# A change to a kernel

A Trainium2 kernel in raw Bass. Each change is traced through the code before it is run; then its result is given, and at the end why.

## The inputs

From the reference program:

~~~python
kernel_name = 'mk_perceiver_d1_seqx_r2_53ed5f'
~~~

The reference program's inputs, by name, type and shape:

~~~text
x: float32 [8, 64, 512]
ctx_1024: float32 [8, 1601, 512]
L0_xattn_Wq: float32 [512, 512]
L0_xattn_bq: float32 [512]
L0_xattn_Wk: float32 [512, 512]
L0_xattn_bk: float32 [512]
L0_xattn_Wv: float32 [512, 512]
L0_xattn_bv: float32 [512]
L0_xattn_Wo: float32 [512, 512]
L0_xattn_bo: float32 [512]
L0_attn_Wl: float32 [512, 512]
L0_attn_Wr: float32 [512, 512]
L0_attn_att_l: float32 [1, 64]
L0_attn_att_r: float32 [1, 64]
L0_attn_Wf: float32 [512, 512]
L0_attn_ln_gamma: float32 [512]
L0_attn_ln_beta: float32 [512]
L0_ffn_router_w: float32 [8, 512]
L0_ffn_router_b: float32 [8]
L0_ffn_w1: float32 [8, 4096, 512]
L0_ffn_b1: float32 [8, 4096]
L0_ffn_w2: float32 [8, 512, 2048]
L0_ffn_b2: float32 [8, 512]
~~~

## The kernel

This version passes the check below. Parts that the changes do not touch are left out, as marked.

~~~python
import concourse.bass as bass
from concourse import mybir
from contextlib import ExitStack
F32 = mybir.dt.float32
I32 = mybir.dt.int32
U32 = mybir.dt.uint32
ALU = mybir.AluOpType
ACT = mybir.ActivationFunctionType
AX = mybir.AxisListType
P = 128
B, S, D = 8, 64, 512
KEYS = 1601
TOK = B * S
T = TOK // P
KD = D // P
JF = KEYS // P
REST = KEYS - JF * P
J = JF + 1
H, HD = 8, 64
E, FF = 8, 2048
M2 = FF // P
W = 64
CH_MAX = 2 * TOK // W + E
PAIRS = B // 2
NC = (KEYS + 511) // 512
NCOLS = [min(512, KEYS - n * 512) for n in range(NC)]
PIECES = 4
SCALE = 1.0 / float(D / 16) ** 0.5
EPS = 1e-5
LOWEST = -3.0e38
class Order:
    def __init__(self, eng, sem, base=0):
        self.eng, self.sem, self.base, self.n = eng, sem, base, 0
    def step(self, ins):
        self.n += 1
        ins.then_inc(self.sem, 1)
        return self.n
    def settle(self, n=None):
        self.eng.wait_ge(self.sem, self.base + (self.n if n is None else n))
    def link(self, ins):
        self.step(ins)
        self.settle()
def perceiver_layer(nc, x, ctx_in, ctxT_in_, wq, bq, wk, bk, wv, bv, wo, bo, wl, wr, att_l, att_r, wf, gamma, beta,
                    rw, rb, w1, b1, w2, b2, out):
    es = ExitStack()
    def sem(name):
        return es.enter_context(nc.semaphore(name))
# ... lines 48 to 54 stand in the diff
        base_i = es.enter_context(nc.sbuf_tensor("base_i", [P, E + 1], I32))
        dest_i = es.enter_context(nc.sbuf_tensor("dest_i", [P, 2, T], I32))
        rows_in = nc.dram_tensor("rows_in", [(CH_MAX + 2) * W, D], F32, kind="Internal").ap()
        rows_out = nc.dram_tensor("rows_out", [(CH_MAX + 2) * W, D], F32, kind="Internal").ap()
        def area(start, *shape):
# ... lines 60 to 66 stand in the diff
            names = "abcd"[:len(shape)]
            return v.rearrange(f"p ({' '.join(names)}) -> p {' '.join(names)}",
                               **dict(zip(names[1:], shape[1:])))
        W1A, W2A, W1B = 0, NW1, NW1 + NW2
        w1buf = [area(W1A, PIECES, 2, KD, 512), area(W1B, PIECES, 2, KD, 512)]
        w2buf = area(W2A, M2, D)
        NT = 2 * KD * KEYS
# ... lines 74 to 141 stand in the diff
        cnt, chs, basef = take(E), take(E), take(E + 1)
        cmp7, cmp9 = take(E, 7), take(E + 1, E)
        endC = at
        at = shared
        b1_s = [take(PIECES, 512) for _ in range(2)]
        cols = take(D)
        b2_s = [cols[0:W, :], take(D)[0:W, :]]
        yrow = cols[W:P, :]
        xg = take(D)[0:W, :]
        xgT = take(KD, W)
        glu = [xn[:, 2, :], take(512)]
# ... lines 153 to 189 stand in the diff
        zero_ok, filled = sem("zero_ok"), sem("filled")
        scattered = sem("scattered")
        w1_in = [[sem(f"w1_in{i}_{n}") for n in range(PIECES)] for i in range(2)]
        w2_in = [sem(f"w2_in{n}") for n in range(2)]
        bias_in = [sem(f"bias_in{i}") for i in range(2)]
# ... lines 195 to 200 left out
        passed = {e.engine: sem(f"passed_{n}") for n, e in (("pe", nc.tensor), ("pool", nc.gpsimd), ("dve", nc.vector))}
        block = es.enter_context(nc.Block())
        def hold(eng, sem_, value):
            eng.wait_ge(sem_, value)
            eng.sem_inc(passed[eng.engine], 1)
        def chunk_range(eng, e):
            lo = eng.value_load(base_i[0:1, bass.ds(e, 1)], min_val=0, max_val=CH_MAX - 1)
            hi = eng.value_load(base_i[0:1, bass.ds(e + 1, 1)], min_val=1, max_val=CH_MAX)
            return lo, hi
# ... lines 210 to 216 stand in the diff
                o_ = n * 2 * KD * 512
                w_ = 2 * KD * NCOLS[n]
                sp.dma_start(ctxT[n].rearrange("p a k c -> p (a k c)"),
                             ctxT_in_[bass.ds(i, 1), :, o_:o_ + w_].rearrange("o p c -> (o p) c")).then_inc(ctxT_in[n], 16)
            def load_rows(i):
                for a_ in range(2):
                    rows = ctx_in[bass.ds(i * 2 + a_, 1), :, :].rearrange("o k d -> (o k) d")
                    sp.dma_start(ctx[a_][:, 0:JF, :],
                                 rows[0:JF * P, :].rearrange("(p j) d -> p j d", j=JF)).then_inc(ctx_in_s, 16)
# ... lines 226 to 234 stand in the diff
                    sp.wait_ge(sc_done, i * NC + (n + 1 - NC))
                    load_turned(i, n)
                sp.wait_ge(av_done, i)
                load_rows(i)
            def load_biases(e, r):
                for a_ in range(2):
                    sp.dma_start(b1_s[r][a_ * W:(a_ + 1) * W, :, :].rearrange("p q c -> p (q c)"),
                                 b1[bass.ds(e, 1), a_, :].rearrange("o c -> (o c)").partition_broadcast(W)).then_inc(bias_in[r], 16)
                sp.dma_start(b2_s[r], b2[bass.ds(e, 1), :].rearrange("o c -> (o c)").partition_broadcast(W)).then_inc(bias_in[r], 16)
# ... lines 244 to 248 left out
            def load_down(e):
                for n in range(2):
                    sp.dma_start(w2buf[:, n * (M2 // 2):(n + 1) * (M2 // 2), :].rearrange("p m d -> p (m d)"),
                                 w2[bass.ds(e, 1), :, n * (NW2 // 2):(n + 1) * (NW2 // 2)].rearrange("o p c -> (o p) c"))\
                      .then_inc(w2_in[n], 16)
            sp.wait_ge(av_done, PAIRS)
# ... lines 255 to 266 stand in the diff
                    _, hi = chunk_range(sp, ep * 2 + r)
                    sp.wait_ge(down_done, hi)
                    load_down(ep * 2 + (r + 1))
                    sp.wait_ge(yrow_ok, hi)
                    load_biases(ep * 2 + (r + 2), r)
                    load_weights(ep * 2 + (r + 2), r)
            _, hi = chunk_range(sp, E - 2)
            sp.wait_ge(down_done, hi)
# ... lines 275 to 280 left out
        def _(pool):
# ... lines 282 to 301 left out
            o.link(g.affine_select(out=place, in_=place, compare_op=ALU.not_equal, fill=1.0, base=-S,
                                   pattern=[[-1, S]], channel_multiplier=1))
            for i in range(2):
# ... lines 305 to 344 stand in the diff
            for k in range(2):
                for t in range(T):
                    pool.indirect_dma_start(
                        out=rows_in, out_offset=bass.IndirectOffsetOnAxis(ap=dest_i[:, k, t:t + 1].bitcast(U32), axis=0),
                        in_=xn[:, t, :], in_offset=None).then_inc(scattered, 16)
            pool.wait_ge(gate_ok, 1)
            pool.wait_ge(scattered, 16 * 2 * T)
# ... lines 352 to 363 left out
            for t in range(T):
                for k in range(2):
                    pool.indirect_dma_start(
                        out=got[:, k, t, :], out_offset=None, in_=rows_out,
                        in_offset=bass.IndirectOffsetOnAxis(ap=dest_i[:, k, t:t + 1].bitcast(U32), axis=0)).then_inc(got_in[t], 16)
        @block.scalar
        def _(act):
            a = nc.scalar
            for dst, src in ((bq_s, bq), (bk_s, bk), (bv_s, bv)):
                act.dma_start(dst, src).then_inc(small_in, 16)
            act.dma_start(rw_s, rw).then_inc(small_in, 16)
            act.dma_start(bo_s, bo.partition_broadcast(P)).then_inc(wide_in, 16)
# ... lines 376 to 381 stand in the diff
                             ACT.Copy).then_inc(xnT_ok, 1)
            act.wait_ge(small_in, 16 * 7)
            for m in range(KD):
                act.wait_ge(q_done, m + 1)
                a.activation(qT[:, m, :], bank[(0, 1, 6, 7)[m]][:, :], ACT.Identity,
                             bias=bq_s[:, m:m + 1]).then_inc(qT_ok, 1)
            for m in range(KD):
                act.wait_ge(qk_done, m + 1)
# ... lines 390 to 433 stand in the diff
                for u in range(2):
                    act.wait_ge(lin_ok, c * 2 + (u + 1))
                    a.activation(glu[u], glu[u], ACT.Silu).then_inc(silu_ok, 1)
                    act.wait_ge(hidt_done, c * 2 + (u + 1))
                    a.activation(hidT[:, u, :, :], bank[5 + u][:, :].rearrange("p (c n) -> p c n", c=4),
                                 ACT.Copy).then_inc(hidT_ok, 1)
        @block.tensor
        def _(pe):
            mm = nc.tensor.matmul
            def tr(dst, src, n=P):
                return nc.tensor.transpose(dst, src, ident[0:n, 0:n])
            def blocks(dst, lhs, rhs):
                for k in range(KD):
                    ins = mm(dst, lhs(k), rhs(k), start=(k == 0), stop=(k == KD - 1))
                return ins
            pe.wait_ge(const_ok, 1)
            for t in range(T):
                pe.wait_ge(xn_ok, t + 1)
                for k in range(KD):
                    ins = tr(bank[2 + t][:, k * P:(k + 1) * P], xn[:, t, k * P:(k + 1) * P])
# ... lines 454 to 462 left out
                    .then_inc(qk_done, 1)
            for t in range(T):
                ins = blocks(bank[0][:, t:t + 1], lambda k: qT[:, k, t * P:(t + 1) * P], lambda k: bk_s[:, k:k + 1])
# ... lines 466 to 558 stand in the diff
                mm(bank[5][:, t * E:(t + 1) * E], below, both[:, t, :], start=True, stop=(t == 0))
                for u in range(t):
                    mm(bank[5][:, t * E:(t + 1) * E], ones, both[:, u, :], start=False, stop=(u == t - 1))
            for t in range(T):
                ins = mm(bank[5][:, T * E:(T + 1) * E], ones, both[:, t, :], start=(t == 0), stop=(t == T - 1))
            ins.then_inc(rank_done, 1)
            def turn_rows(n):
                hold(pe, xg_in, n)
                for k in range(KD):
                    ins = tr(bank[7][:, k * W:(k + 1) * W], xg[:, k * P:(k + 1) * P], W)
                ins.then_inc(xgt_done, 1)
            def up(r, q):
                for k in range(KD):
                    for a_ in range(2):
                        ins = mm(bank[q][a_ * W:(a_ + 1) * W, :], xgT[:, k, :], w1buf[r][:, q, a_, k, :],
# ... lines 574 to 607 left out
                            down(1, n)
        @block.vector
# ... lines 610 to 711 stand in the diff
            o.link(v.tensor_tensor(lg, bank[4][:, 0:T * E].rearrange("p (t e) -> p t e", t=T), wideT(rb_s), ALU.add))
            def pick(src, best, hot):
# ... lines 714 to 775 left out
def kernel(**inputs):
# ... lines 777 to 785 left out
    b1 = a["L0_ffn_b1"].reshape(E, 2, 2, 2, 512)
# ... lines 787 to 810 left out
    ins, args = {}, []
    for name, arr in arrays.items():
        arr = np.ascontiguousarray(arr)
        ins[f"in_{name}"] = arr
        args.append(nc.dram_tensor(f"in_{name}", arr.shape, mybir.dt.from_np(arr.dtype), kind="ExternalInput").ap())
    args.append(nc.dram_tensor("out", (TOK, D), F32, kind="ExternalOutput").ap())
# ... lines 817 to 819 left out
~~~

## The check

Each version is built for the chip and then run in the instruction-level simulator with its race detector on. The run must end, and the outputs must be finite and agree with the reference within bounds. A version can fail by a data race, a semaphore race, a deadlock, NaN or inf, wrong values, a read of memory that it has not written, or a refusal by the build. The simulator fills memory that was never written with NaN and refuses most reads of bytes that still belong to an earlier tile.

## Change 1, to the kernel above

~~~diff
--- before.py
+++ after.py
@@ -48,7 +48,7 @@
     with es:
         NW1 = M2 * 2 * KD * P
         NW2 = M2 * D
-        NARENA = 53100
+        NARENA = 53184
         arena = es.enter_context(nc.sbuf_tensor("arena", [P, NARENA], F32))
         psum = es.enter_context(nc.psum_tensor("psum", [P, 8 * 512], F32))
         bank = [psum[:, i * 512:(i + 1) * 512] for i in range(8)]
@@ -60,7 +60,7 @@
             n = 1
             for s in shape:
                 n *= s
-            assert start + n <= NARENA
+            assert start + n <= NARENA, start + n
             v = arena[:, start:start + n]
             if len(shape) == 1:
                 return v
@@ -74,68 +74,54 @@
         NCTX = J * D
         ctxT = [area(n * 2 * KD * 512, 2, KD, NCOLS[n]) for n in range(NC)]
         ctx = [area(NT + i * NCTX, J, D) for i in range(2)]
-        at = NT
-        wq_s = area(at, KD, D)
-        wk_s = area(at + KD * D, KD, D)
-        xnT = area(at + 2 * KD * D, KD, TOK)
-        qT = area(at + 3 * KD * D, KD, TOK)
-        NB = KD * D
-        att_tmp = area(W1B, 4, 512)
-        assert NT + 2 * NCTX <= W1B + 2048
-        at = W1B + 2048
-        wv_s, wo_s, wl_s, wr_s, wf_s = (area(at + i * NB, KD, D) for i in range(5))
-        aT = area(at + 5 * NB, KD, TOK)
-        qkT = area(at + 6 * NB, KD, TOK)
-        vT = qkT
-        hT = aT
-        fr = wv_s.rearrange("p k d -> p (k d)").rearrange("p (t d) -> p t d", t=T)
-        hsT = vT
-        xT = hT
-        assert 7 * NB + 2048 <= NW1
-        at = W1B + NW1
+        at = NT + 2 * NCTX
         def take(*shape):
             nonlocal at
-            v = area(at, *shape)
             n = 1
-            for s in shape:
-                n *= s
+            for d_ in shape:
+                n *= d_
             at += n
-            return v
+            return area(at - n, *shape)
+        wv_s, wo_s, wl_s, wr_s, wf_s = (take(KD, D) for _ in range(5))
+        wq_s, wk_s, xnT, qT = wl_s, wr_s, wf_s, wo_s
+        qkT = take(KD, TOK)
+        x2T = qkT
+        pr = take(KEYS)
+        bo_s = pr[:, 0:D]
+        ao = take(D)
+        place = take(S)
+        same = take(P)
+        zeros = take(P)
+        assert at <= W1B + NW1, at
+        at = W1B + NW1
         xres = take(T, D)
         xn = take(T, D)
-        h_nat = xn
         ident = take(P)
-        ones = take(P)
-        same = take(P)
-        below = take(P)
-        place = take(S)
-        bq_s, bk_s, bv_s = take(KD), take(KD), take(KD)
-        iota = take(E)
-        over = take(7)
-        tri = take(E + 1, E)
-        rb_s = take(E)
-        rw_s = take(KD, E)
-        attl_s, attr_s = take(HD), take(HD)
-        stats, mv, rstd = take(T, 6), take(T, 2), take(T)
-        half = take(1)
         gate = take(2, T)
         shared = at
-        pr = take(KEYS)
-        prT = take(J, P)
+        gamma_s, beta_s = take(D), take(D)
         qp = take(KD, P)
-        ao = take(D)
+        v_nat, vT, h_nat, hT, fr, att_p = take(D), take(KD, P), take(D), take(KD, P), take(D), take(D)
+        wide = [take(D) for _ in range(2)]
+        yn, hsT = v_nat, vT
+        aT = hT
+        ones = take(P)
+        below = take(P)
+        bq_s, bk_s, bv_s = take(KD), take(KD), take(KD)
+        iota, over, tri = take(E), take(7), take(E + 1, E)
+        rb_s, rw_s = take(E), take(KD, E)
+        attl_s, attr_s = take(HD), take(HD)
+        stats, mv, rstd, half = take(T, 6), take(T, 2), take(T), take(1)
         bkq = take(T)
         bkq1, mx, mxr, nb, den, rec = (take(1) for _ in range(6))
-        bo_s = take(D)
-        zeros = take(D)
+        sl, sr, slm, srx = take(H), take(H), take(H), take(2)
+        lg = take(T, E)
+        over_prT = at
+        prT = take(J, P)
         endB = at
-        at = shared
-        lk = [take(D) for _ in range(2)]
-        spread = [take(2, H, S) for _ in range(1)][0]
-        gamma_s, beta_s = take(D), take(D)
-        sl, sr, slm, srx = take(T, H), take(T, H), take(T, H), take(2)
-        mxl = take(P)
-        lg, eq, cand, oh1, oh2, lg2, both, rank = (take(T, E) for _ in range(8))
+        at = over_prT
+        mxl = wide[0][:, 0:P]
+        eq, cand, oh1, oh2, lg2, both, rank = (take(T, E) for _ in range(7))
         top = take(2, T)
         idx, ew, wsum = take(T), take(T), take(T)
         dst_f = take(2, T)
@@ -153,37 +139,36 @@
         hid = [xn[:, 3, :], take(512)]
         hidT = xn[:, 0:2, :].rearrange("p u (c n) -> p u c n", c=4)
         endD = at
-        print("SBUF floats", endB, endC, endD)
         assert max(endB, endC, endD) <= NARENA, (endB, endC, endD)
         got = area(W1A, 2, T, D)
-        x_in = sem("x_in")
+        x_in = [sem(f"x_in{t}") for t in range(T)]
         wqk_in = sem("wqk_in")
         small_in = sem("small_in")
-        wide_in = sem("wide_in")
+        wide_in, gb_in = sem("bo_in"), sem("gamma_beta_in")
         ctxT_in = [sem(f"ctxT_in{n}") for n in range(NC)]
         ctx_in_s = sem("ctx_in")
         wc_in = sem("wc_in")
         const_ok = sem("const_ok")
         p_order, v_order, a_order = sem("p_order"), sem("v_order"), sem("a_order")
-        rstd_ok = sem("rstd_ok")
-        var_ok = sem("var_ok")
-        xn_ok = sem("xn_ok")
-        xb_ok = sem("xb_ok")
+        var_ok = [sem(f"var{n}_ok") for n in range(4)]
+        rstd_ok = [sem(f"rstd{n}_ok") for n in range(4)]
+        xn_ok, xb_ok = sem("xn_ok"), sem("xb_ok")
         xt_done, xnT_ok = sem("xt_done"), sem("xnT_ok")
         q_done, qT_ok = sem("q_done"), sem("qT_ok")
         qk_done, qkT_ok = sem("qk_done"), sem("qkT_ok")
         bkq_done, bkq_ok = sem("bkq_done"), sem("bkq_ok")
         qp_ok, sc_done, row_order, nb_ok, exp_ok = sem("qp_ok"), sem("sc_done"), sem("row_order"), sem("nb_ok"), sem("exp_ok")
-        prt_done, prt_act, prt_dve = sem("prt_done"), sem("prt_act"), sem("prt_dve")
+        prt_done, prT_ok = sem("prt_done"), sem("prT_ok")
         av_done, rec_ok, ao_ok, at_done, aT_ok = sem("av_done"), sem("rec_ok"), sem("ao_ok"), sem("at_done"), sem("aT_ok")
-        v_done, vT_ok = sem("v_done"), sem("vT_ok")
+        v_done, v_ok, vt_done, vT_ok = sem("v_done"), sem("v_ok"), sem("vt_done"), sem("vT_ok")
         o_done, x1_ok = sem("o_done"), sem("x1_ok")
         h_ok, ht_done, hT_ok = sem("h_ok"), sem("ht_done"), sem("hT_ok")
-        f_done, fr_ok = sem("f_done"), sem("fr_ok")
-        srs_ok, srT_done, mxl_ok, srm_done = sem("srs_ok"), sem("srT_done"), sem("mxl_ok"), sem("srm_done")
+        fl_done, fr_done, fr_ok = sem("fl_done"), sem("fr_done"), sem("fr_ok")
+        side_order, sr_ok, srT_done, mxl_ok, srm_done = sem("side_order"), sem("sr_ok"), sem("srT_done"), sem("mxl_ok"), sem("srm_done")
         spread_ok, st_done, arg_ok, pexp_ok = sem("spread_ok"), sem("st_done"), sem("arg_ok"), sem("pexp_ok")
         pden_done, pn_ok, hs_done, hsT_ok = sem("pden_done"), sem("pn_ok"), sem("hs_done"), sem("hsT_ok")
-        wf_done, yn_ok, x2_ok = sem("wf_done"), sem("yn_ok"), sem("x2_ok")
+        wf_done, yn_ok, g_order, x2_ok = sem("wf_done"), sem("yn_ok"), sem("g_order"), sem("x2_ok")
+        n_order = sem("n_order")
         xn2_ok, x2t_done, xT_ok = sem("xn2_ok"), sem("x2t_done"), sem("xT_ok")
         lg_done, top_ok, ew_ok, hot_ok, rank_done = sem("lg_done"), sem("top_ok"), sem("ew_ok"), sem("hot_ok"), sem("rank_done")
         base_ok, dest_ok, gate_ok = sem("base_ok"), sem("dest_ok"), sem("gate_ok")
@@ -210,7 +195,7 @@
         @block.sync
         def _(sp):
             for t in range(T):
-                sp.dma_start(xres[:, t, :], x[t * P:(t + 1) * P, :]).then_inc(x_in, 16)
+                sp.dma_start(xres[:, t, :], x[t * P:(t + 1) * P, :]).then_inc(x_in[t], 16)
             sp.dma_start(wq_s, wq).then_inc(wqk_in, 16)
             sp.dma_start(wk_s, wk).then_inc(wqk_in, 16)
             def load_turned(i, n):
@@ -226,9 +211,10 @@
                     sp.dma_start(ctx[a_][0:REST, JF, :], rows[JF * P:KEYS, :]).then_inc(ctx_in_s, 16)
             for n in range(NC):
                 load_turned(0, n)
+            load_rows(0)
+            sp.dma_start(wv_s, wv).then_inc(wc_in, 16)
             sp.wait_ge(bkq_done, 1)
-            load_rows(0)
-            for src, dst in ((wv, wv_s), (wo, wo_s), (wl, wl_s), (wr, wr_s), (wf, wf_s)):
+            for src, dst in ((wo, wo_s), (wl, wl_s), (wr, wr_s), (wf, wf_s)):
                 sp.dma_start(dst, src).then_inc(wc_in, 16)
             with sp.Fori(1, PAIRS) as i:
                 for n in range(NC):
@@ -255,12 +241,7 @@
             load_weights(0, 0)
             load_down(0)
             sp.wait_ge(lg_done, T)
-            sp.wait_ge(pn_ok, T)
             load_weights(1, 1)
-            sp.wait_ge(gate_ok, 1)
-            sp.wait_ge(scattered, 16 * 2 * T)
-            load_biases(0, 0)
-            load_biases(1, 1)
             sp.wait_ge(base_ok, 1)
             with sp.Fori(0, E // 2 - 1) as ep:
                 for r in range(2):
@@ -305,40 +286,47 @@
                 o.link(g.memset(same[i * S:(i + 1) * S, i * S:(i + 1) * S], 1.0))
             for e in range(1, E + 1):
                 o.link(g.memset(tri[:, e, 0:e], 1.0))
-            o.settle()
             g.memset(zeros, 0.0).then_inc(const_ok, 1)
-            pool.wait_ge(const_ok, 1)
-            for n in range((CH_MAX + 2) * W // P):
-                pool.dma_start(rows_in[n * P:(n + 1) * P, :], zeros).then_inc(filled, 16)
-                pool.dma_start(rows_out[n * P:(n + 1) * P, :], zeros).then_inc(filled, 16)
-            def layer_rstd(n):
-                pool.wait_ge(var_ok, n + 1)
-                g.tensor_tensor(rstd[:, n % T:n % T + 1], mv[:, n % T, 1:2], half, ALU.pow).then_inc(rstd_ok, 1)
+            def layer_rstd(kind, n, col):
+                pool.wait_ge(var_ok[kind], n + 1)
+                g.tensor_tensor(rstd[:, col:col + 1], mv[:, col, 1:2], half, ALU.pow).then_inc(rstd_ok[kind], 1)
             for n in range(T):
-                layer_rstd(n)
+                layer_rstd(0, n, n)
             pool.wait_ge(wide_in, 16)
             for t in range(T):
                 pool.wait_ge(xn_ok, t + 1)
                 g.tensor_tensor(xres[:, t, :], xres[:, t, :], bo_s, ALU.add).then_inc(xb_ok, 1)
             def queries(i):
                 g.tensor_copy(qp, qkT[:, :, bass.ds(i * P, P)]).then_inc(qp_ok, 1)
+            def tile_rows(ap, t):
+                return ap[:, bass.ds(t, 1), :].rearrange("p o d -> p (o d)")
+            def tile_c(t, more):
+                layer_rstd(1, t, 1)
+                if more:
+                    pool.wait_ge(sc_done, t * NC + 2 * NC)
+                    queries(t + 2)
+                layer_rstd(2, t, 2)
+                og = Order(pool, g_order, t * 2)
+                pool.wait_ge(yn_ok, t + 1)
+                og.link(g.tensor_tensor(yn, yn, gamma_s, ALU.mult))
+                og.link(g.tensor_tensor(yn, yn, beta_s, ALU.add))
+                rows = tile_rows(xres, t)
+                g.tensor_tensor(rows, rows, yn, ALU.add).then_inc(x2_ok, 1)
+                layer_rstd(3, t, 3)
             pool.wait_ge(qkT_ok, KD)
             queries(0)
-            with pool.Fori(1, PAIRS) as i:
-                pool.wait_ge(sc_done, i * NC)
-                queries(i)
-            for n in range(T, 3 * T):
-                layer_rstd(n)
-            for t in range(T):
-                pool.wait_ge(yn_ok, t + 1)
-                if t == 0:
-                    pool.wait_ge(wide_in, 48)
-                buf = xn[:, t, :]
-                o.link(g.tensor_tensor(buf, buf, gamma_s, ALU.mult))
-                o.link(g.tensor_tensor(buf, buf, beta_s, ALU.add))
-                g.tensor_tensor(xres[:, t, :], xres[:, t, :], buf, ALU.add).then_inc(x2_ok, 1)
-            for n in range(3 * T, 4 * T):
-                layer_rstd(n)
+            pool.wait_ge(sc_done, NC)
+            queries(1)
+            pool.wait_ge(gb_in, 32)
+            with pool.Fori(0, PAIRS - 2) as t:
+                tile_c(t, True)
+            tile_c(PAIRS - 2, False)
+            pool.wait_ge(const_ok, 1)
+            wide_zeros = zeros.unsqueeze(1).to_broadcast([P, KD, P])
+            for n in range((CH_MAX + 2) * W // P):
+                for table in (rows_in, rows_out):
+                    pool.dma_start(table[n * P:(n + 1) * P, :].rearrange("p (k c) -> p k c", k=KD), wide_zeros).then_inc(filled, 16)
+            tile_c(PAIRS - 1, False)
             pool.wait_ge(filled, 32 * ((CH_MAX + 2) * W // P))
             pool.wait_ge(dest_ok, 1)
             pool.wait_ge(xn2_ok, T)
@@ -376,6 +364,8 @@
             act.dma_start(rb_s, rb.partition_broadcast(P)).then_inc(small_in, 16)
             act.dma_start(attl_s, att_l.partition_broadcast(P)).then_inc(small_in, 16)
             act.dma_start(attr_s, att_r.partition_broadcast(P)).then_inc(small_in, 16)
+            act.dma_start(gamma_s, gamma.partition_broadcast(P)).then_inc(gb_in, 16)
+            act.dma_start(beta_s, beta.partition_broadcast(P)).then_inc(gb_in, 16)
             for t in range(T):
                 act.wait_ge(xt_done, t + 1)
                 a.activation(xnT[:, :, t * P:(t + 1) * P], bank[2 + t][:, :].rearrange("p (k c) -> p k c", k=KD),
@@ -390,44 +380,62 @@
                 a.activation(qkT[:, m, :], bank[2 + m][:, :], ACT.Copy).then_inc(qkT_ok, 1)
             act.wait_ge(bkq_done, 1)
             a.activation(bkq, bank[0][:, 0:T], ACT.Copy).then_inc(bkq_ok, 1)
-            with act.Fori(0, PAIRS) as i:
+            def wide_exp(i):
                 act.wait_ge(nb_ok, i + 1)
                 a.activation(pr, psum[:, 0:KEYS], ACT.Exp, bias=nb, scale=SCALE, accum_out=den).then_inc(exp_ok, 1)
-                for n in (0, 2):
+            def turned_exps(i):
+                for n in range(NC):
                     act.wait_ge(prt_done, i * NC + (n + 1))
-                    a.activation(prT[:, 4 * n:4 * n + 4, :], bank[4][:, :].rearrange("p (j c) -> p j c", j=4),
-                                 ACT.Copy).then_inc(prt_act, 1)
-                act.wait_ge(at_done, i + 1)
-                a.activation(aT[:, :, bass.ds(i * P, P)], bank[7][:, :].rearrange("p (k c) -> p k c", k=KD),
-                             ACT.Copy).then_inc(aT_ok, 1)
-            act.wait_ge(aT_ok, PAIRS)
-            act.dma_start(gamma_s, gamma.partition_broadcast(P)).then_inc(wide_in, 16)
-            act.dma_start(beta_s, beta.partition_broadcast(P)).then_inc(wide_in, 16)
-            for m in range(KD):
-                act.wait_ge(v_done, m + 1)
-                a.activation(vT[:, m, :], bank[m][:, :], ACT.Identity, bias=bv_s[:, m:m + 1]).then_inc(vT_ok, 1)
-            for t in range(T):
-                act.wait_ge(ht_done, t + 1)
-                a.activation(hT[:, :, t * P:(t + 1) * P], bank[t][:, :].rearrange("p (k c) -> p k c", k=KD),
-                             ACT.Copy).then_inc(hT_ok, 1)
-            for t in range(T):
-                act.wait_ge(f_done, 2 * t + 2)
-                a.activation(fr[:, t, :], bank[t][:, :], ACT.Copy).then_inc(fr_ok, 1)
-            for t in range(T):
+                    if n < NC - 1:
+                        ins = a.activation(prT[:, 4 * n:4 * n + 4, :], bank[n].rearrange("p (j c) -> p j c", j=4), ACT.Copy)
+                    else:
+                        ins = a.activation(prT[0:REST, JF, :], bank[n][0:REST, 0:P], ACT.Copy)
+                    ins.then_inc(prT_ok, 1)
+            def turned(dst, src, done, n, ok):
+                act.wait_ge(done, n)
+                a.activation(dst, src.rearrange("p (k c) -> p k c", k=KD), ACT.Copy).then_inc(ok, 1)
+            def values(t):
+                act.wait_ge(v_done, t + 1)
+                a.activation(v_nat, bank[5], ACT.Copy).then_inc(v_ok, 1)
+                act.wait_ge(vt_done, t + 1)
+                for k in range(KD):
+                    ins = a.activation(vT[:, k, :], bank[6][:, k * P:(k + 1) * P], ACT.Identity, bias=bv_s[:, k:k + 1])
+                ins.then_inc(vT_ok, 1)
+                turned(hT, bank[5], ht_done, t + 1, hT_ok)
+            def right_side(t):
+                act.wait_ge(fr_done, t + 1)
+                a.activation(fr, bank[7], ACT.Copy).then_inc(fr_ok, 1)
+            def heads(t):
                 act.wait_ge(arg_ok, t + 1)
-                a.activation(att_tmp[:, t, :], att_tmp[:, t, :], ACT.Exp).then_inc(pexp_ok, 1)
-            for t in range(T):
-                for b2_ in range(2):
-                    act.wait_ge(hs_done, 2 * t + b2_ + 1)
-                    a.activation(hsT[:, :, t * P + b2_ * S:t * P + (b2_ + 1) * S],
-                                 bank[4 + 2 * (t % 2) + b2_][:, 0:KD * S].rearrange("p (k c) -> p k c", k=KD),
-                                 ACT.Copy).then_inc(hsT_ok, 1)
-            for t in range(T):
-                act.wait_ge(x2t_done, t + 1)
-                a.activation(xT[:, :, t * P:(t + 1) * P], bank[t][:, :].rearrange("p (k c) -> p k c", k=KD),
-                             ACT.Copy).then_inc(xT_ok, 1)
+                a.activation(att_p, att_p, ACT.Exp).then_inc(pexp_ok, 1)
+                act.wait_ge(hs_done, t + 1)
+                for b_ in range(2):
+                    ins = a.activation(hsT[:, :, b_ * S:(b_ + 1) * S], bank[6 + b_][:, 0:KD * S].rearrange("p (k c) -> p k c", k=KD), ACT.Copy)
+                ins.then_inc(hsT_ok, 1)
+            wide_exp(0)
+            turned_exps(0)
+            turned(aT, bank[0], at_done, 1, aT_ok)
+            with act.Fori(1, PAIRS) as i:
+                values(i - 1)
+                wide_exp(i)
+                right_side(i - 1)
+                turned_exps(i)
+                heads(i - 1)
+                turned(aT, bank[0], at_done, i + 1, aT_ok)
+            values(PAIRS - 1)
+            right_side(PAIRS - 1)
+            heads(PAIRS - 1)
+            for t in range(T):
+                turned(x2T[:, :, t * P:(t + 1) * P], bank[(0, 1, 2, 3)[t]], x2t_done, t + 1, xT_ok)
             act.wait_ge(top_ok, 1)
             a.activation(ew, ew, ACT.Exp).then_inc(ew_ok, 1)
+            act.wait_ge(gate_ok, 1)
+            act.wait_ge(scattered, 16 * 2 * T)
+            for e in range(2):
+                for a_ in range(2):
+                    act.dma_start(b1_s[e][a_ * W:(a_ + 1) * W, :, :].rearrange("p q c -> p (q c)"),
+                                  b1[e, a_, :].partition_broadcast(W)).then_inc(bias_in[e], 16)
+                act.dma_start(b2_s[e], b2[e, :].partition_broadcast(W)).then_inc(bias_in[e], 16)
             act.wait_ge(base_ok, 1)
             total = act.value_load(base_i[0:1, E:E + 1], min_val=1, max_val=CH_MAX)
             with act.Fori(0, total) as c:
@@ -466,93 +474,109 @@
             ins.then_inc(bkq_done, 1)
             pe.wait_ge(qkT_ok, KD)
             pe.wait_ge(bkq_ok, 1)
-            with pe.Fori(0, PAIRS) as i:
-                hold(pe, qp_ok, i + 1)
-                for n in range(NC):
-                    hold(pe, ctxT_in[n], i * 16 + 16)
-                    for k in range(KD):
-                        for a_ in range(2):
-                            ins = mm(psum[a_ * S:(a_ + 1) * S, n * 512:n * 512 + NCOLS[n]], qp[:, k, a_ * S:(a_ + 1) * S],
-                                     ctxT[n][:, a_, k, :], start=(k == 0), stop=(k == KD - 1))
-                    ins.then_inc(sc_done, 1)
+            def scores(i, n):
+                hold(pe, ctxT_in[n], i * 16 + 16)
+                for k in range(KD):
+                    for a_ in range(2):
+                        ins = mm(psum[a_ * S:(a_ + 1) * S, n * 512:n * 512 + NCOLS[n]], qp[:, k, a_ * S:(a_ + 1) * S],
+                                 ctxT[n][:, a_, k, :], start=(k == 0), stop=(k == KD - 1))
+                ins.then_inc(sc_done, 1)
+            def turn_exps(i):
                 hold(pe, exp_ok, i + 1)
                 for n in range(NC):
-                    if n >= 2:
-                        hold(pe, (prt_act, prt_dve)[n % 2], i * 2 + 1)
                     for j in range(4 * n, min(4 * n + 4, J)):
                         w_ = REST if j == JF else P
-                        ins = tr(bank[4 + n % 2][0:w_, (j % 4) * P:(j % 4 + 1) * P], pr[:, j * P:j * P + w_])
+                        ins = tr(bank[n][0:w_, (j % 4) * P:(j % 4 + 1) * P], pr[:, j * P:j * P + w_])
                     ins.then_inc(prt_done, 1)
-                hold(pe, ctx_in_s, i * 64 + 64)
-                for j in range(J):
+            def weigh(i, js):
+                for j in js:
+                    if j == 0:
+                        hold(pe, ctx_in_s, i * 64 + 64)
                     if j % 4 == 0:
-                        n = j // 4
-                        hold(pe, (prt_act, prt_dve)[n % 2], i * 2 + (n // 2 + 1))
+                        hold(pe, prT_ok, i * NC + (j // 4 + 1))
                     w_ = REST if j == JF else P
                     for a_ in range(2):
-                        ins = mm(bank[6][a_ * S:(a_ + 1) * S, :], prT[0:w_, j, a_ * S:(a_ + 1) * S], ctx[a_][0:w_, j, :],
+                        ins = mm(bank[4][a_ * S:(a_ + 1) * S, :], prT[0:w_, j, a_ * S:(a_ + 1) * S], ctx[a_][0:w_, j, :],
                                  start=(j == 0), stop=(j == J - 1))
-                ins.then_inc(av_done, 1)
-                hold(pe, ao_ok, i + 1)
+                    if j == J - 1:
+                        ins.then_inc(av_done, 1)
+            def turn(dst, src, ok, n, done):
+                hold(pe, ok, n)
                 for k in range(KD):
-                    ins = tr(bank[7][:, k * P:(k + 1) * P], ao[:, k * P:(k + 1) * P])
-                ins.then_inc(at_done, 1)
-            pe.wait_ge(aT_ok, PAIRS)
+                    ins = tr(dst[:, k * P:(k + 1) * P], src[:, k * P:(k + 1) * P])
+                ins.then_inc(done, 1)
+            def project(dst, lhsT, w_, ok, n, done):
+                hold(pe, ok, n)
+                blocks(dst, lambda k: lhsT[:, k, :], lambda k: w_[:, k, :]).then_inc(done, 1)
+            def step_bc(i, b, c):
+                t = i - 1
+                if b:
+                    hold(pe, qp_ok, i + 1)
+                    scores(i, 0)
+                if c:
+                    project(bank[5], aT, wv_s, aT_ok, t + 1, v_done)
+                if b:
+                    scores(i, 1)
+                if c:
+                    turn(bank[6], v_nat, v_ok, t + 1, vt_done)
+                if b:
+                    scores(i, 2)
+                if c:
+                    project(bank[7], vT, wo_s, vT_ok, t + 1, o_done)
+                if b:
+                    scores(i, 3)
+                if c:
+                    turn(bank[5], h_nat, h_ok, t + 1, ht_done)
+                    project(bank[6], hT, wl_s, hT_ok, t + 1, fl_done)
+                    blocks(bank[7], lambda k: hT[:, k, :], lambda k: wr_s[:, k, :]).then_inc(fr_done, 1)
+                if b:
+                    turn_exps(i)
+                if c:
+                    hold(pe, sr_ok, t + 1)
+                    tr(bank[5][0:H, 0:P], sr).then_inc(srT_done, 1)
+                if b:
+                    weigh(i, range(0, 2))
+                if c:
+                    hold(pe, mxl_ok, t + 1)
+                    mm(bank[5][:, 256:256 + H], mxl[0:H, :], ident[0:H, 0:H], start=True, stop=True).then_inc(srm_done, 1)
+                if b:
+                    weigh(i, range(2, 5))
+                if c:
+                    hold(pe, spread_ok, t + 1)
+                    for n in range(2):
+                        ins = mm(bank[6 + n], same, wide[n], start=True, stop=True)
+                    ins.then_inc(st_done, 1)
+                if b:
+                    weigh(i, range(5, 8))
+                if c:
+                    hold(pe, pexp_ok, t + 1)
+                    mm(bank[5], same, att_p, start=True, stop=True).then_inc(pden_done, 1)
+                if b:
+                    weigh(i, range(8, 10))
+                if c:
+                    hold(pe, pn_ok, t + 1)
+                    for h in range(H):
+                        for b_ in range(2):
+                            q = (h % 2) * HD
+                            ins = mm(bank[6 + b_][q:q + HD, (h // 2) * S:(h // 2 + 1) * S],
+                                     fr[b_ * S:(b_ + 1) * S, h * HD:(h + 1) * HD],
+                                     att_p[b_ * S:(b_ + 1) * S, h * S:(h + 1) * S], start=True, stop=True)
+                    ins.then_inc(hs_done, 1)
+                if b:
+                    weigh(i, range(10, J))
+                if c:
+                    project(bank[5], hsT, wf_s, hsT_ok, t + 1, wf_done)
+                if b:
+                    turn(bank[0], ao, ao_ok, i + 1, at_done)
+            step_bc(0, True, False)
             pe.wait_ge(wc_in, 16 * 5)
-            for m in range(KD):
-                blocks(bank[m][:, :], lambda k: wv_s[:, k, m * P:(m + 1) * P], lambda k: aT[:, k, :]).then_inc(v_done, 1)
-            pe.wait_ge(vT_ok, KD)
-            for t in range(T):
-                blocks(bank[4 + t][:, :], lambda k: vT[:, k, t * P:(t + 1) * P], lambda k: wo_s[:, k, :]).then_inc(o_done, 1)
-            for t in range(T):
-                pe.wait_ge(h_ok, t + 1)
-                for k in range(KD):
-                    ins = tr(bank[t][:, k * P:(k + 1) * P], h_nat[:, t, k * P:(k + 1) * P])
-                ins.then_inc(ht_done, 1)
-            for t in range(T):
-                pe.wait_ge(hT_ok, t + 1)
-                blocks(bank[4 + t][:, :], lambda k: hT[:, k, t * P:(t + 1) * P], lambda k: wl_s[:, k, :]).then_inc(f_done, 1)
-                blocks(bank[t][:, :], lambda k: hT[:, k, t * P:(t + 1) * P], lambda k: wr_s[:, k, :]).then_inc(f_done, 1)
-            for t in range(T):
-                pe.wait_ge(srs_ok, t + 1)
-                tr(bank[4 + t][0:H, 0:P], sr[:, t, :]).then_inc(srT_done, 1)
-                pe.wait_ge(mxl_ok, t + 1)
-                mm(bank[4 + t][:, 256:256 + H], mxl[0:H, :], ident[0:H, 0:H], start=True, stop=True).then_inc(srm_done, 1)
-            def self_scores(t):
-                pe.wait_ge(spread_ok, t + 1)
-                if t == 0:
-                    pe.wait_ge(fr_ok, T)
-                mm(bank[0][:, :], same, spread[:, 0, :, :].rearrange("p h n -> p (h n)"), start=True, stop=True)
-                mm(bank[1][:, :], same, spread[:, 1, :, :].rearrange("p h n -> p (h n)"), start=True, stop=True).then_inc(st_done, 1)
-            def self_weigh(t):
-                pe.wait_ge(pexp_ok, t + 1)
-                mm(bank[2 + t % 2][:, :], same, att_tmp[:, t, :], start=True, stop=True).then_inc(pden_done, 1)
-                pe.wait_ge(pn_ok, t + 1)
-                if t >= 2:
-                    pe.wait_ge(hsT_ok, 2 * (t - 1))
-                for b_ in range(2):
-                    for h in range(H):
-                        q = (h % 2) * HD
-                        ins = mm(bank[4 + 2 * (t % 2) + b_][q:q + HD, (h // 2) * S:(h // 2 + 1) * S],
-                                 fr[b_ * S:(b_ + 1) * S, t, h * HD:(h + 1) * HD],
-                                 att_tmp[b_ * S:(b_ + 1) * S, t, h * S:(h + 1) * S], start=True, stop=True)
-                    ins.then_inc(hs_done, 1)
-            self_scores(0)
-            for t in range(T):
-                if t + 1 < T:
-                    self_scores(t + 1)
-                self_weigh(t)
-            for t in range(T):
-                pe.wait_ge(hsT_ok, 2 * t + 2)
-                blocks(bank[t][:, :], lambda k: hsT[:, k, t * P:(t + 1) * P], lambda k: wf_s[:, k, :]).then_inc(wf_done, 1)
-            for t in range(T):
-                pe.wait_ge(xn2_ok, t + 1)
-                for k in range(KD):
-                    ins = tr(bank[t][:, k * P:(k + 1) * P], xn[:, t, k * P:(k + 1) * P])
-                ins.then_inc(x2t_done, 1)
-            for t in range(T):
+            with pe.Fori(1, PAIRS) as i:
+                step_bc(i, True, True)
+            step_bc(PAIRS, False, True)
+            for t in range(T):
+                turn(bank[t], xn[:, t, :], xn2_ok, t + 1, x2t_done)
                 pe.wait_ge(xT_ok, t + 1)
-                blocks(bank[4][:, t * E:(t + 1) * E], lambda k: xT[:, k, t * P:(t + 1) * P], lambda k: rw_s[:, k, :])\
+                blocks(bank[4][:, t * E:(t + 1) * E], lambda k: x2T[:, k, t * P:(t + 1) * P], lambda k: rw_s[:, k, :])\
                     .then_inc(lg_done, 1)
             pe.wait_ge(hot_ok, 1)
             for t in range(T):
@@ -610,102 +634,121 @@
         def _(dve):
             v = nc.vector
             o = Order(dve, v_order)
-            def norm_stats(n, src):
-                t = n % T
-                o.link(v.bn_stats(stats[:, t, :], src))
-                o.link(v.bn_aggr(mv[:, t, :], stats[:, t, :]))
-                v.tensor_scalar(mv[:, t, 1:2], mv[:, t, 1:2], EPS, None, ALU.add).then_inc(var_ok, 1)
-            def normalise(n, dst, src):
-                t = n % T
-                dve.wait_ge(rstd_ok, n + 1)
-                return v.tensor_scalar(dst, src, mv[:, t, 0:1], rstd[:, t:t + 1], ALU.subtract, ALU.mult)
-            for t in range(T):
-                if t == 0:
-                    dve.wait_ge(x_in, 16 * T)
-                norm_stats(t, xres[:, t, :])
-            for t in range(T):
-                normalise(t, xn[:, t, :], xres[:, t, :]).then_inc(xn_ok, 1)
-            dve.wait_ge(bkq_ok, 1)
-            with dve.Fori(0, PAIRS) as i:
+            def norm_stats(kind, col, src, oc):
+                dve.sem_inc(passed[dve.engine], 1)
+                oc.link(v.bn_stats(stats[:, col, :], src))
+                dve.sem_inc(passed[dve.engine], 1)
+                oc.link(v.bn_aggr(mv[:, col, :], stats[:, col, :]))
+                v.tensor_scalar(mv[:, col, 1:2], mv[:, col, 1:2], EPS, None, ALU.add).then_inc(var_ok[kind], 1)
+            def normalise(kind, n, col, dst, src):
+                dve.wait_ge(rstd_ok[kind], n + 1)
+                return v.tensor_scalar(dst, src, mv[:, col, 0:1], rstd[:, col:col + 1], ALU.subtract, ALU.mult)
+            for t in range(T):
+                dve.wait_ge(x_in[t], 16)
+                norm_stats(0, t, xres[:, t, :], o)
+                if t:
+                    normalise(0, t - 1, t - 1, xn[:, t - 1, :], xres[:, t - 1, :]).then_inc(xn_ok, 1)
+            normalise(0, T - 1, T - 1, xn[:, T - 1, :], xres[:, T - 1, :]).then_inc(xn_ok, 1)
+            def tile_rows(ap, t):
+                return ap[:, bass.ds(t, 1), :].rearrange("p o d -> p (o d)")
+            def row_max(i):
                 ob = Order(dve, row_order, i * 3)
                 ob.link(v.tensor_copy(bkq1, bkq[:, bass.ds(i, 1)]))
-                dve.wait_ge(sc_done, i * NC + NC)
+                hold(dve, sc_done, i * NC + NC)
                 ob.link(v.tensor_reduce(mx, psum[:, 0:KEYS], AX.X, ALU.max))
                 ob.link(v.tensor_tensor(mxr, mx, bkq1, ALU.add))
                 v.tensor_scalar(nb, bkq1, mxr, SCALE, ALU.subtract, ALU.mult).then_inc(nb_ok, 1)
+            def row_recip(i):
                 dve.wait_ge(exp_ok, i + 1)
                 v.reciprocal(rec, den).then_inc(rec_ok, 1)
-                for n in (1, 3):
-                    dve.wait_ge(prt_done, i * NC + (n + 1))
-                    if n == 1:
-                        v.tensor_copy(prT[:, 4:8, :], bank[5][:, :].rearrange("p (j c) -> p j c", j=4)).then_inc(prt_dve, 1)
-                    else:
-                        v.tensor_copy(prT[0:REST, JF, :], bank[5][0:REST, 0:P]).then_inc(prt_dve, 1)
-                dve.wait_ge(av_done, i + 1)
-                dve.wait_ge(rec_ok, i + 1)
-                v.tensor_scalar(ao, bank[6][:, :], rec, None, ALU.mult).then_inc(ao_ok, 1)
-            for t in range(T):
-                dve.wait_ge(o_done, t + 1)
-                dve.wait_ge(xb_ok, t + 1)
-                o.link(v.tensor_tensor(xres[:, t, :], bank[4 + t][:, :], xres[:, t, :], ALU.add))
-                norm_stats(T + t, xres[:, t, :])
-                normalise(T + t, xn[:, t, :], xres[:, t, :]).then_inc(h_ok, 1)
-            for t in range(T):
-                for side, (att, dst) in enumerate(((attl_s, sl), (attr_s, sr))):
-                    tmp = lk[side]
-                    if side:
-                        dve.wait_ge(fr_ok, t + 1)
-                        o.link(v.scalar_tensor_tensor(out=tmp, in0=fr[:, t, :], scalar=0.01, in1=fr[:, t, :],
-                                                      op0=ALU.mult, op1=ALU.max))
-                    else:
-                        dve.wait_ge(f_done, 2 * t + 1)
-                        o.link(v.tensor_scalar(tmp, bank[4 + t][:, :], 0.01, None, ALU.mult))
-                        o.link(v.tensor_tensor(tmp, bank[4 + t][:, :], tmp, ALU.max))
-                    th = tmp.rearrange("p (h d) -> p h d", h=H)
-                    o.link(v.tensor_tensor(th, th, att.unsqueeze(1).to_broadcast([P, H, HD]), ALU.mult))
-                    ins = v.tensor_reduce(dst[:, t, :], th, AX.X, ALU.add)
-                    if side:
-                        ins.then_inc(srs_ok, 1)
-                    else:
-                        o.step(ins)
-            o.settle()
-            for t in range(T):
+            def attended(i):
+                hold(dve, av_done, i + 1)
+                hold(dve, rec_ok, i + 1)
+                v.tensor_scalar(ao, bank[4], rec, None, ALU.mult).then_inc(ao_ok, 1)
+            def add_cross(t):
+                on = Order(dve, n_order, t * 9)
+                hold(dve, o_done, t + 1)
+                rows = tile_rows(xres, t)
+                on.link(v.tensor_tensor(rows, bank[7], rows, ALU.add))
+                norm_stats(1, 1, rows, on)
+                normalise(1, t, 1, h_nat, rows).then_inc(h_ok, 1)
+            def side(t, n):
+                os_ = Order(dve, side_order, t * 10 + 4 * n)
+                tmp = wide[n]
+                if n:
+                    dve.wait_ge(fr_ok, t + 1)
+                    os_.link(v.scalar_tensor_tensor(out=tmp, in0=fr, scalar=0.01, in1=fr, op0=ALU.mult, op1=ALU.max))
+                else:
+                    dve.wait_ge(fl_done, t + 1)
+                    os_.link(v.tensor_scalar(tmp, bank[6], 0.01, None, ALU.mult))
+                    os_.link(v.tensor_tensor(tmp, bank[6], tmp, ALU.max))
+                th = tmp.rearrange("p (h d) -> p h d", h=H)
+                att = (attl_s, attr_s)[n]
+                os_.link(v.tensor_tensor(th, th, att.unsqueeze(1).to_broadcast([P, H, HD]), ALU.mult))
+                ins = v.tensor_reduce((sl, sr)[n], th, AX.X, ALU.add)
+                if n:
+                    ins.then_inc(sr_ok, 1)
+                else:
+                    os_.link(ins)
+            def spread_left(t):
+                os_ = Order(dve, side_order, t * 10 + 6)
                 dve.wait_ge(srT_done, t + 1)
-                o.link(v.tensor_reduce(srx[0:H, :], bank[4 + t][0:H, 0:P].rearrange("h (b m) -> h b m", b=2), AX.X, ALU.max))
+                os_.link(v.tensor_reduce(srx[0:H, :], bank[5][0:H, 0:P].rearrange("h (b m) -> h b m", b=2), AX.X, ALU.max))
                 v.tensor_copy(mxl[0:H, :].rearrange("h (b m) -> h b m", b=2),
                               srx[0:H, :].unsqueeze(2).to_broadcast([H, 2, S])).then_inc(mxl_ok, 1)
                 dve.wait_ge(srm_done, t + 1)
-                o.link(v.tensor_tensor(slm[:, t, :], sl[:, t, :], bank[4 + t][:, 256:256 + H], ALU.add))
-            def spread_left(t):
-                if t:
-                    dve.wait_ge(st_done, t)
-                wide = place.unsqueeze(1).to_broadcast([P, H, S])
-                o.link(v.tensor_tensor(spread[:, 0, :, :], sl[:, t, :].unsqueeze(2).to_broadcast([P, H, S]), wide, ALU.mult))
-                v.tensor_tensor(spread[:, 1, :, :], slm[:, t, :].unsqueeze(2).to_broadcast([P, H, S]), wide, ALU.mult)\
+                os_.link(v.tensor_tensor(slm, sl, bank[5][:, 256:256 + H], ALU.add))
+                mask = place.unsqueeze(1).to_broadcast([P, H, S])
+                os_.link(v.tensor_tensor(wide[0].rearrange("p (h n) -> p h n", h=H), sl.unsqueeze(2).to_broadcast([P, H, S]), mask, ALU.mult))
+                v.tensor_tensor(wide[1].rearrange("p (h n) -> p h n", h=H), slm.unsqueeze(2).to_broadcast([P, H, S]), mask, ALU.mult)\
                     .then_inc(spread_ok, 1)
-            spread_left(0)
-            for t in range(T):
+            def exponents(t):
+                os_ = Order(dve, side_order, t * 10 + 9)
                 dve.wait_ge(st_done, t + 1)
-                dst = att_tmp[:, t, :]
-                o.link(v.tensor_tensor(dst.rearrange("p (h n) -> p h n", h=H),
-                                       bank[0][:, :].rearrange("p (h n) -> p h n", h=H),
-                                       sr[:, t, :].unsqueeze(2).to_broadcast([P, H, S]), ALU.add))
-                v.tensor_tensor(dst, dst, bank[1][:, :], ALU.subtract).then_inc(arg_ok, 1)
-                if t + 1 < T:
-                    dve.wait_ge(arg_ok, t + 1)
-                    spread_left(t + 1)
+                os_.link(v.tensor_tensor(att_p.rearrange("p (h n) -> p h n", h=H), bank[6].rearrange("p (h n) -> p h n", h=H),
+                                         sr.unsqueeze(2).to_broadcast([P, H, S]), ALU.add))
+                v.tensor_tensor(att_p, att_p, bank[7], ALU.subtract).then_inc(arg_ok, 1)
+            def shares(t):
+                on = Order(dve, n_order, t * 9 + 3)
                 dve.wait_ge(pden_done, t + 1)
-                o.link(v.reciprocal(lk[t % 2], bank[2 + t % 2][:, :]))
-                v.tensor_tensor(dst, dst, lk[t % 2], ALU.mult).then_inc(pn_ok, 1)
-            for t in range(T):
+                on.link(v.reciprocal(wide[0], bank[5]))
+                v.tensor_tensor(att_p, att_p, wide[0], ALU.mult).then_inc(pn_ok, 1)
+            def add_self(t):
+                on = Order(dve, n_order, t * 9 + 4)
                 dve.wait_ge(wf_done, t + 1)
-                o.link(v.tensor_tensor(xn[:, t, :], bank[t][:, :], xn[:, t, :], ALU.add))
-                norm_stats(2 * T + t, xn[:, t, :])
-                normalise(2 * T + t, xn[:, t, :], xn[:, t, :]).then_inc(yn_ok, 1)
-            for t in range(T):
-                dve.wait_ge(x2_ok, t + 1)
-                norm_stats(3 * T + t, xres[:, t, :])
-                normalise(3 * T + t, xn[:, t, :], xres[:, t, :]).then_inc(xn2_ok, 1)
+                on.link(v.tensor_tensor(yn, bank[5], h_nat, ALU.add))
+                norm_stats(2, 2, yn, on)
+                normalise(2, t, 2, yn, yn).then_inc(yn_ok, 1)
+                hold(dve, x2_ok, t + 1)
+                rows = tile_rows(xres, t)
+                norm_stats(3, 3, rows, on)
+                normalise(3, t, 3, tile_rows(xn, t), rows).then_inc(xn2_ok, 1)
+            dve.wait_ge(bkq_ok, 1)
+            dve.wait_ge(small_in, 16 * 7)
+            row_max(0)
+            row_recip(0)
+            attended(0)
+            dve.wait_ge(xb_ok, T)
+            with dve.Fori(1, PAIRS) as i:
+                t = i - 1
+                add_cross(t)
+                row_max(i)
+                side(t, 0)
+                row_recip(i)
+                side(t, 1)
+                spread_left(t)
+                exponents(t)
+                shares(t)
+                attended(i)
+                add_self(t)
+            t = PAIRS - 1
+            add_cross(t)
+            side(t, 0)
+            side(t, 1)
+            spread_left(t)
+            exponents(t)
+            shares(t)
+            add_self(t)
             dve.wait_ge(lg_done, T)
             wideE = lambda ap: ap.unsqueeze(2).to_broadcast([P, T, E])
             wideT = lambda ap: ap.unsqueeze(1).to_broadcast([P, T, E])
~~~

### Trace

1. The diff, in order.
   - NARENA goes from 53100 to 53184 floats; the assert in `area` gains a message.
   - The arena is laid out anew. ctxT and ctx stay. Five weights, qkT, pr, ao, place, same and zeros sit below W1B + NW1. wq_s, wk_s, xnT and qT alias wl_s, wr_s, wf_s and wo_s. bo_s aliases pr, x2T aliases qkT, mxl aliases wide[0].
   - Semaphores: x_in, var_ok and rstd_ok are split. gb_in, v_ok, vt_done, fl_done, fr_done, side_order, n_order, g_order and prT_ok are new.
   - sync: load_rows(0) and wv move ahead of bkq_done. The pn_ok wait and the bias loads leave.
   - gpsimd: the table fill moves between tile_c(2) and tile_c(3), with a 128-wide broadcast zero source.
   - scalar: gamma and beta load early, the pair loop carries self-attention, and the bias loads come here.
   - tensor: `step_bc` interleaves scores of pair i (banks 0-3), weighing (bank 4), self-attention of tile i-1 (banks 5-7), and the ao transpose (bank 0).
   - vector: a matching interleave with per-trip Order bases.

2. Space. NW1 = 16·2·4·128 = 16384 and NW2 = 8192, so W1B = 24576 and W1B + NW1 = 40960. NT = 2·4·1601 = 12808 and NCTX = 13·512 = 6656, so `at` starts at 26120. Five weights reach 36360, qkT 38408, pr 40009, ao 40521, place 40585, same 40713, zeros 40841, which is within 40960. Above: xres and xn to 45056, ident 45184, gate 45192 (= shared), gamma and beta 46216, qp 46728, six D-sized blocks 49800, wide 50824, ones and below 51080, the three biases 51092, iota/over/tri 51179, rb and rw 51219, attl/attr 51347, stats to half 51384, bkq 51388, six singles 51394, sl/sr/slm/srx 51420, lg 51452, prT 53116. endB = 53116 ≤ 53184. In bytes 53184·4 = 212736, plus base_i 36 and dest_i 32, gives 212804. The Trainium skill's SBUF page leaves about 208 KiB = 212992 per partition. It fits.

3. Aliases early on. Can `dst=wl_s` overwrite wq_s too soon? wo, wl, wr and wf load after `sp.wait_ge(bkq_done, 1)`, which follows the q, qk and bkq matmuls in PE order. wv_s aliases nothing early. pr over bo_s: the gpsimd adds precede `queries(0)`, then qp_ok, sc_done, nb_ok and the Exp write. That chain closes it.

4. Order counts on vector. n_order per tile: add_cross gives 1 + 2 = 3, shares base +3 gives one, add_self base +4 gives 1 + 2 + 2 = 5, total 9 = the stride. side_order: 4, then 2 (base 4), 3 (base 6), 1 (base 9), total 10 = the stride. g_order has two links and stride 2. row_order has three. All agree.

5. qp. queries(1) waits `sc_done, NC`. In the loop t = 0 waits 8 then queries(2), and t = 1 waits 12 then queries(3). Each overwrite follows the scores that read the previous qp.

6. Progress of the first interleaved trip. PE with i = 1: scores(1,0), project on aT_ok 1, scores(1,1), turn on v_ok 1, scores(1,2), project on vT_ok 1, scores(1,3), turn on h_ok 1. Scalar supplies `values(0)` before `wide_exp(1)`. Vector runs add_cross(0), with rstd from gpsimd's `layer_rstd(1, 0, 1)`, before row_max(1). gpsimd then needs sc_done 8, which PE gives before any dependence on h_ok. No cycle appears here. For the last trip, step_bc(4, False, True) uses tile 3, and values(3), right_side(3) and heads(3) exist.

7. Bank 0 across trips. Trip 0 ends with `turn(bank[0], ao, ao_ok, i + 1, at_done)`, raising at_done to 1. Scalar then performs `turned(aT, bank[0], at_done, 1, aT_ok)`, which reads all 512 columns of bank 0. What does PE write next? It waits `wc_in` 80, then step_bc(1, True, True) begins with `hold(pe, qp_ok, i + 1)` (value 2) and `scores(i, 0)`, whose only wait is `hold(pe, ctxT_in[n], i * 16 + 16)` (value 32). NCOLS[0] = 512, so its first matmuls write `psum[a_*S:(a_+1)*S, 0:512]`: bank 0, partitions 0-63 and 64-127. The wait on aT_ok comes only afterwards, in `project(bank[5], aT, wv_s, aT_ok, t + 1, v_done)`.

8. Does another wait carry the scalar read indirectly? qp_ok 2 comes from queries(1), which waits `sc_done, NC` and lies behind gpsimd work from before the read. ctxT_in[0] = 32 comes from sync's load_turned(1, 0), gated by `sp.wait_ge(sc_done, i * NC + (n + 1 - NC))` = 1. wc_in is the weight loads, all but wv gated by bkq_done. None follows aT_ok 1. So scalar's read and PE's write of bank 0 are unordered. All those waits can be met well before ao is ready, so PE can go straight from the transpose to the scores.

9. A middle trip, i = 2: qp_ok 3 comes from tile_c(0), which waits var_ok[1] ≥ 1 and sc_done 8, both raised during trip 1 before the trip's final transpose. ctxT_in[0] = 48 needs only sc_done 5. The same hole recurs, and again for i = 3. After the final trip no scores follow (`b` is False), so there it is closed. The Trainium skill's PSUM page says a TensorE write and a ScalarE read on one bank and quadrant together are a collision, and the bits and values are not arbitrated. The removed code transposed into bank 7, which scores never touch.

10. Other banks. Bank 4: in the pair trips scalar does not read it. Vector's `attended` reads it, and ao_ok precedes the final transpose, so the next weigh is ordered. Banks 1-3: turned exps are read by scalar before each prT_ok hold in `weigh`, so that closes.

11. The fill source. zeros occupies 40713-40841, inside w1buf[1] (24576-40960). The 26 fill DMAs (CH_MAX = 24, 13 rounds of two) read it, and `filled` is waited on only by gpsimd after tile_c(3). Sync's `load_weights(1, 1)` waits `lg_done, T`, which depends on tile_c(3)'s rstd, not on `filled`. The body of load_weights is left out. On the printed waits this is a second unordered pair, a DMA read against a DMA write.

12. Bias loads: on scalar after gate_ok and scattered, writing 45192-50312. Their former readers (of gamma, beta, h_nat, hsT and wide[0], among others) ended before the logits. Ordered.

13. Weighing. Step 8 is met first, at the start of pair 1, on every schedule as a missing ordering. Step 11 comes much later and repeats the same class. No space, count or deadlock fault showed. The forecast is a race report on PSUM bank 0 between scalar's copy into aT and the next pair's score matmuls.

Verdict before the run: it fails with a data race (chance of passing: 4 in 100).

### Result

The version failed with a data race.

~~~text
PsumBankConflict: PSUM bank conflict (core 0): Activation READ(psum) and the earlier PE WRITE(psum) both use PSUM bank 0, partitions 0-31, and nothing orders them: the earlier instruction is PE instruction #146 and engine Activation is only synchronized with PE instructions through #139.
Prior Instruction I-1000 :  PE Matmult out=[dt.float32@psum_set:[[4096, 64], [1, 512]]] in=[dt.float32@arena_set+1536:[[53184, 128], [1, 512]], dt.float32@arena_set+46600:[[53184, 128], [1, 64]]] start_tensor_calc=False stop_tensor_calc=True tile_size=(128, 64) tile_position=(0, 0) 
Current Instruction I-690 : ACT Activation wait:S[at_done]>=1 out=[dt.float32@arena_set+48264:[[53184, 128], [1, 512]]] in=[dt.float32@psum_set:[[4096, 128], [1, 512]], 0, 1, 0] func=ActivationFunctionType.Copy  update:S[aT_ok]++1
~~~

## Trying a fix

Steps 7 and 8 found it: I-690 is scalar's bank 0 copy after at_done 1, I-1000 the next score matmul. PE must wait for aT_ok before scores, and, for bank 5 and yn/v_nat, for the previous xn2_ok; step 11's zeros load must wait for filled.

~~~diff
--- before.py
+++ after.py
@@ -242,4 +242,5 @@
             load_down(0)
             sp.wait_ge(lg_done, T)
+            sp.wait_ge(filled, 32 * ((CH_MAX + 2) * W // P))
             load_weights(1, 1)
             sp.wait_ge(base_ok, 1)
@@ -513,6 +514,9 @@
                 if b:
                     hold(pe, qp_ok, i + 1)
+                    if c:
+                        hold(pe, aT_ok, t + 1)
                     scores(i, 0)
                 if c:
+                    hold(pe, xn2_ok, t)
                     project(bank[5], aT, wv_s, aT_ok, t + 1, v_done)
                 if b:
~~~

The aT_ok wait orders scalar's copy before bank 0 is rewritten. The xn2_ok wait covers add_self's bank 5 read and gpsimd's yn reads, which the aT_ok wait does not, since attended raises ao_ok before add_self. Its producer, tile_c(t - 1), needs only sc_done 4t + 4, already reached, so no cycle appears. The filled total is 416, and no fill waits on sync's load. The remaining risk is a hazard in left-out lines or another hidden reuse. Chance of passing: 77 in 100.

The patched version passed the check.

The pass confirms that the three waits together suffice in the simulator; none was tested alone, and the patched version was not run on a chip. The `aT_ok` wait cures the reported race. "must" is too strong for that wait: by the printed code, transposing into `bank[7]` also serves. For yn, `x2_ok` suffices. "Its producer, tile_c(t - 1)" is `add_self`; tile_c also needs `var_ok` and `yn_ok`. The "zeros load" is `load_weights(1, 1)`; `zeros` is the buffer that the fills read. That this load overwrites `zeros` is inferred, since the body of `load_weights` is left out, so the need for the `filled` wait rests on lines that are not printed.

## Why change 1 failed

The rule, from the message and the code: an engine may rewrite a part of a bank that another engine reads only once that read is ordered before the write, by a wait or a chain of waits. Before the change, PE's next write to `bank[7]` came after `exp_ok`, which scalar raised after its copy. A chip is harmed too: colliding reads mostly return wrong data (PSUM page, status 1004), and even without overlap the scores could replace the transpose before it is copied.

The trace in hindsight. The forecast before the first run was right, and steps 7 and 8 decided it. Step 9's recurrence at i = 2 and 3 follows from the code but was not run.

Step 10, headed "Other banks", leaves out bank 5. Vector's `on.link(v.tensor_tensor(yn, bank[5], h_nat, ALU.add))` had no wait ordering it before the next trip's `project(bank[5], aT, ...)`, and yn shared v_nat with scalar's copy. The patched version orders both with `hold(pe, xn2_ok, t)`.

Step 11's second race leans on a `load_weights` whose body is not printed; the patched version waits on `filled`. No run reported either further fault.

To carry over. When a serial kernel is interleaved into a software pipeline, take each engine's last read of each PSUM bank and each shared buffer in a trip, and find the wait, direct or through other engines, that orders it before the next write by another engine. A wait placed after the write on the writing engine does not count.
